# A change to a kernel

A Trainium2 kernel in raw Bass. Each change is traced through the code before it is run; then its result is given, and at the end why.

## The inputs

From the reference program:

~~~python
kernel_name = 'mk_macaron_d1_jaxref_r8_d56d55'
_drawn_inputs = setup_inputs
def setup_inputs(seed: int=0):
    np.random.seed(seed)
    _w = jnp.asarray
    def _L0_attn_setup():
        import jax, jax.numpy as jnp
        import numpy as np
        import math
        N_EMBD = 128
        N_HEAD = 16
        BLOCK_SIZE = 128
        B, T = (4, 128)
        key = jax.random.key(seed)
        ks = jax.random.split(key, 7)
        C = N_EMBD
        return {'x': jax.random.normal(ks[0], (B, T, C), dtype=jnp.float32), 'Wqk': jax.random.normal(ks[1], (C, 2 * C), dtype=jnp.float32) * 0.02, 'bqk': jnp.zeros((2 * C,), dtype=jnp.float32), 'Wgate': jax.random.normal(ks[2], (C, N_HEAD), dtype=jnp.float32) * 0.02, 'bgate': jnp.zeros((N_HEAD,), dtype=jnp.float32), 'Wproj': jax.random.normal(ks[3], (C, C), dtype=jnp.float32) * 0.02, 'bproj': jnp.zeros((C,), dtype=jnp.float32)}
    _L0_attn_in = _L0_attn_setup()
    def _L0_ffn_setup():
        import jax, jax.numpy as jnp
        import numpy as np
        B, T, D, E = (4, 128, 128, 8)
        HD = 4 * D
        key = jax.random.key(seed)
        k1, k2, k3, k4 = jax.random.split(key, 4)
        std = 0.5 * D ** (-0.5)
        bound = 3.0 ** 0.5 * std
        x = jax.random.normal(k1, (B, T, D), dtype=jnp.float32)
        router_w = jax.random.normal(k2, (E, D), dtype=jnp.float32) * 0.02
        expert_fc = jax.random.uniform(k3, (E, D, HD), dtype=jnp.float32, minval=-bound, maxval=bound)
        expert_proj = jax.random.normal(k4, (E, D, HD), dtype=jnp.float32) * 0.02
        return {'x': x, 'router_w': router_w, 'expert_fc': expert_fc, 'expert_proj': expert_proj}
    _L0_ffn_in = _L0_ffn_setup()
    _d = {'L0_attn_x': _L0_attn_in['x'], 'L0_attn_Wqk': _L0_attn_in['Wqk'], 'L0_attn_bqk': _L0_attn_in['bqk'], 'L0_attn_Wgate': _L0_attn_in['Wgate'], 'L0_attn_bgate': _L0_attn_in['bgate'], 'L0_attn_Wproj': _L0_attn_in['Wproj'], 'L0_attn_bproj': _L0_attn_in['bproj'], 'L0_ffn_router_w': _L0_ffn_in['router_w'], 'L0_ffn_expert_fc': _L0_ffn_in['expert_fc'], 'L0_ffn_expert_proj': _L0_ffn_in['expert_proj']}
    _x0 = _d['L0_attn_x']
    _d['L0_attn_x'] = jax.random.normal(jax.random.fold_in(jax.random.key(seed), 1), (8, 512, 128), dtype=_x0.dtype)
    del _x0
    return _d
def setup_inputs(seed=0):
    import zlib
    import numpy as np
    out = dict(_drawn_inputs(seed))
    spreads = {'L0_attn_bqk': (0.0, 0.8), 'L0_attn_bgate': (0.0, 0.8), 'L0_attn_bproj': (0.0, 0.1)}
    factors = {'L0_attn_Wqk': 8.0, 'L0_attn_Wgate': 8.0, 'L0_attn_Wproj': 8.0}
    for name, (base, spread) in spreads.items():
        noise = np.random.default_rng([zlib.crc32(name.encode()), seed]).standard_normal(out[name].shape)
        drawn = base * np.exp(spread * noise) if base else spread * noise
        out[name] = jnp.asarray(drawn.astype(out[name].dtype))
    for name, factor in factors.items():
        out[name] = (out[name] * factor).astype(out[name].dtype)
    return out
~~~

## The kernel

This version passes the check below. Parts that the changes do not touch are left out, as marked.

~~~python
import concourse.bass as bass
from concourse import mybir
from contextlib import ExitStack
B, T, C = 8, 512, 128
N_TILES = B * T // 128
N_HEADS, HEAD = 16, 8
WINDOWS = [max(4, 128 // 2 ** h) for h in range(N_HEADS)]
DENSE = 4
LIGHT = N_HEADS - DENSE
LC = LIGHT * HEAD
SHIFTS = 4
E, HID = 8, 512
KT = HID // 128
SEG = ((slice(0, 12), slice(12, N_TILES)), (slice(0, 20), slice(20, N_TILES)))
SEG_TILES = [[s.stop - s.start for s in segs] for segs in SEG]
MOST = max(max(n) for n in SEG_TILES)
NBS = [[n + E - 1 for n in ns] for ns in SEG_TILES]
BLOCK0 = [(0, n[0]) for n in NBS]
NB = sum(NBS[0])
SCALE = HEAD ** -0.5
EPS = 1e-5
BIG = 1e30
NP = NB // 2
CROSS = [n[0] // 2 for n in NBS]
LQ, DK, LK, GL = 0, LC, LC + DENSE * HEAD, LC + C
QKG = LC + C + N_HEADS
UNITS = 7
RG = 2
GROUPS = N_TILES // RG
LN1 = (slice(0, 6), slice(6, 12), slice(12, 22), slice(22, N_TILES))
LN2 = (slice(0, 12), slice(12, 20), slice(20, N_TILES))
LN_TILES = max(s.stop - s.start for s in (*LN1, *LN2))
OUT_BANK = (2, 6)
ROW = 2 * C + 1
NO_TOKEN = 2.0
PAD = 8
PREV = [min(w, 128) for w in WINDOWS[:DENSE]]
SCORE_AT = []
for h in range(DENSE):
    SCORE_AT.append((h // 2, 0 if h % 2 == 0 else 128 + PREV[h - 1]))
BANK_COLS = [sum(128 + PREV[h] for h in (0, 1)), sum(128 + PREV[h] for h in (2, 3))]
CONST = {"ident": 128, "below": 128, "first_of_ties": E, "block_no": max(max(n) for n in NBS), "full_blocks": MOST,
# ... lines 43 to 47 left out
CONST_COLS = _at
SOON = CONST_AT["mask_first"][0]
def macaron(nc, x_in, w_qkg, b_qkg, w_q4, w_k4, b_q4, b_k4, w_proj, b_proj, w_router, w_fc, w_out, consts, out):
    f32, bf16, i32, u32 = mybir.dt.float32, mybir.dt.bfloat16, mybir.dt.int32, mybir.dt.uint32
    ALU, ACT, AX = mybir.AluOpType, mybir.ActivationFunctionType, mybir.AxisListType
    ds = bass.ds
    ctx = ExitStack()
    with ctx:
        def sb(name, shape, dt=f32):
            return ctx.enter_context(nc.sbuf_tensor(name, shape, dt))
        def sem(name):
            return ctx.enter_context(nc.semaphore(name))
        bank = [ctx.enter_context(nc.psum_tensor(f"bank{i}", [128, 512], f32)) for i in range(8)]
        rows = sb("rows", [128, N_TILES, ROW])
        xn, x, token = rows[:, :, 0:C], rows[:, :, C:2 * C], rows[:, :, 2 * C]
        late = sb("late", [128, N_TILES * C + 2 * DENSE * 256])
        yg = late[:, 0:N_TILES * C].rearrange("p (n c) -> p n c", c=C)
        P = late[:, N_TILES * C:].rearrange("p (u h k) -> p u h k", u=2, h=DENSE)
# ... lines 66 to 69 left out
        rstd = sb("rstd", [128, N_TILES])
# ... lines 71 to 86 left out
        def const(name):
            a, b = CONST_AT[name]
            return cst[:, a:b]
# ... lines 90 to 96 left out
        before = sb("before", [128, E * MOST])
# ... lines 98 to 126 left out
        part = sb("part", [128, SHIFTS, 4, LC])
        part4 = sb("part4", [128, SHIFTS, 4, HEAD])
# ... lines 129 to 133 left out
        osh = sb("osh", [128, 4, LC])
        o4 = sb("o4", [128, 4 * HEAD])
        nmax = sb("nmax", [128, 4, DENSE])
        PT = sb("PT", [128, 2, DENSE, 2, 128])
# ... lines 138 to 147 left out
        rows_d = nc.dram_tensor("rows_d", [NB * 128, C], f32, kind="Internal")
        late_rows_d = nc.dram_tensor("late_rows_d", [NB * 128, ROW], f32, kind="Internal")
        y_d = nc.dram_tensor("y_d", [NB * 128, C], f32, kind="Internal")
        k_d = nc.dram_tensor("k_d", [PAD + B * T, LC], f32, kind="Internal")
# ... lines 152 to 165 left out
        step_s = sem("vector_step")
        xres_s = sem("residual_updated")
        cent_s = sem("rows_centred")
        sq_s = sem("squares_ready")
        var_s = sem("squares_summed")
        rstd_s = sem("spread_known")
        rt_px_s = sem("route_rows_transposed")
        rt_T_s = sem("route_transposes_copied")
        logit_s = sem("logits_ready")
        hot_s = sem("expert_choice_ready")
        rank_s = sem("ranks_ready")
        slot_s = sem("slots_ready")
        scat_s = [sem(f"rows_scattered{n}") for n in range(2)]
# ... lines 179 to 204 left out
        ptc_s = sem("dense_probs_copied")
        pv_s = sem("dense_outputs_ready")
        lprod_s = sem("light_products_ready")
        lsc_s = sem("light_scores_ready")
        lp_s = sem("light_probs_ready")
        lpart_s = sem("light_parts_ready")
        gl_s = sem("gate_logits_ready")
        ge_s = sem("gates_ready")
        gated_s = sem("gated_ready")
        gp_s = sem("gated_transposed")
        gT_s = sem("gated_copied")
        proj_s = sem("projection_ready")
        att_s = sem("attention_added")
        out_s = sem("output_stored")
        FILL = 8
        EARLY_OUT = 12
        LATE = ((0, 8), (8, NBS[1][0]), (NBS[1][0], NB))
        def placed(f, h):
            return sum(SEG_TILES[g][h] for g in range(f + 1))
        def probs_after(i, n):
            return 16 * i + 4 + 2 * n
        def batch(i):
            return slice(4 * i, 4 * i + 4)
        def len_of(tiles):
            return tiles.stop - tiles.start
        def runs(lo, hi, alone):
            cuts = sorted({lo, hi, *(c for a in alone for c in (a, a + 1) if lo <= c <= hi)})
            return list(zip(cuts, cuts[1:]))
        def ahead(i, n, k):
            i, n = i + (n + k) // UNITS, (n + k) % UNITS
            return (i, n) if i < B else None
        def unit(n):
            if n == 0:
                return 0, [(h, h * 128, 128) for h in range(DENSE)]
            t, k = (n + 1) // 2, (n - 1) % 2
            return t, [(h, SCORE_AT[h][1], 128 + PREV[h]) for h in (2 * k, 2 * k + 1)]
        block = ctx.enter_context(nc.Block())
        def normalise_batch(eng, i):
            eng.wait_ge(rstd_s, len(SEG[0]) + 1 + [4 * i < tiles.stop for tiles in LN2].index(True))
            if i:
                eng.wait_ge(a_px_s, i)
            eng.tensor_tensor(xb[:, :, :], xn[:, ds(i * 4, 4), :],
                              rstd[:, ds(i * 4, 4)].unsqueeze(2).to_broadcast([128, 4, C]), ALU.mult).then_inc(xb_s, 1)
        def light_products(eng, i, u):
            lq = qkg[:, u, :, LQ:LQ + LC]
            eng.wait_ge(ks_s[u], (i // 2 + 1) * 32 * SHIFTS)
            if i:
                eng.wait_ge(lsc_s, i)
            eng.tensor_tensor(prod4[:, :, :, :], ks4[:, u, :, :, :],
                              lq[:, :, 0:HEAD].unsqueeze(1).to_broadcast([128, SHIFTS, 4, HEAD]), ALU.mult)
            eng.tensor_tensor(prod[:, :, :, :], ks[:, u, :, :, :],
                              lq.unsqueeze(1).to_broadcast([128, SHIFTS, 4, LC]), ALU.mult).then_inc(lprod_s, 1)
        def light_parts(eng, i, u):
            eng.wait_ge(lp_s, i + 1)
            eng.tensor_tensor(part4[:, :, :, :].rearrange("p s t d -> p (s t) d"),
                              ks4[:, u, :, :, :].rearrange("p s t d -> p (s t) d"),
                              pl4[:, 0:SHIFTS, :, 0].rearrange("p s t -> p (s t)").unsqueeze(2).to_broadcast(
                                  [128, SHIFTS * 4, HEAD]), ALU.mult)
            eng.tensor_tensor(part[:, :, :, :].rearrange("p s t (h d) -> p (s t h) d", d=HEAD),
                              ks[:, u, :, :, :].rearrange("p s t (h d) -> p (s t h) d", d=HEAD),
                              pl4[:, SHIFTS:, :, :].rearrange("p s t h -> p (s t h)").unsqueeze(2).to_broadcast(
                                  [128, SHIFTS * 4 * LIGHT, HEAD]), ALU.mult).then_inc(lpart_s, 1)
        @block.sync
        def _(sp):
            for n, tiles in enumerate(LN1):
                sp.dma_start(x[:, tiles, :], x_v[:, tiles, :]).then_inc(x_in_s[n], 16)
                if n == 0:
                    sp.dma_start(cst[:, 0:SOON], consts[:, 0:SOON]).then_inc(const_s, 16)
                    sp.dma_start(wr[:, :], w_router).then_inc(route_w_s, 16)
# ... lines 274 to 282 left out
            for dst, src in ((wqkg, w_qkg), (wq4, w_q4), (wk4, w_k4), (bq4, b_q4), (bk4, b_k4), (wproj, w_proj)):
                sp.dma_start(dst[:, :], src).then_inc(att_w_s, 16)
            sp.dma_start(bqkg[:, :], b_qkg.to_broadcast([128, QKG])).then_inc(att_w_s, 16)
            sp.dma_start(bproj[:, :], b_proj.to_broadcast([128, C])).then_inc(att_w_s, 16)
            def load(f, j):
                src = late_rows_d[ds(j * 256, 256), 0:C] if f else rows_d[ds(j * 256, 256), :]
                sp.dma_start(xs[:, :, :], src.rearrange("(u p) c -> p u c", p=128)).then_inc(ld_s, 16)
            def load_late(f, k):
                if f:
                    a, b = LATE[k]
                    sp.dma_start(xid[:, a:b, :], late_rows_d[a * 128:b * 128, C:].rearrange("(n p) c -> p n c", p=128)
                                 ).then_inc(xid_s[k], 16)
            def store(f, j, v):
                if f:
                    return
                sp.wait_ge(y_s, 2 * j + v + 1)
                sp.dma_start(y_d[ds(j * 256 + v * 128, 128), :], ys[:, v, :]).then_inc(st_s[v], 16)
            def ffn(f):
                def step(j, first=False, last=False):
                    if not first:
                        store(f, j - 1, 1)
                    if not last:
                        sp.wait_ge(px_s, j + (NP * f + 2))
                        load(f, j + 2)
                    store(f, j, 0)
                sp.wait_ge(scat_s[0], 16 * placed(f, 0))
                load(f, 0)
                load_late(f, 0)
                sp.wait_ge(px_s, NP * f + 1)
                load(f, 1)
                load_late(f, 1)
                step(0, first=True)
                with sp.Fori(1, CROSS[f] - 2) as j:
                    step(j)
                sp.wait_ge(scat_s[1], 16 * placed(f, 1))
                load_late(f, 2)
                with sp.Fori(CROSS[f] - 2, NP - 2) as j:
                    step(j)
                step(NP - 2, last=True)
                step(NP - 1, last=True)
                store(f, NP - 1, 1)
# ... lines 324 to 339 left out
            for i in range(B):
                keys(i, i % 2)
                a, b = i * FILL, min((i + 1) * FILL, NB)
                if a < b:
                    sp.dma_start(late_rows_d[a * 128:b * 128, :].rearrange("(p n) c -> p n c", p=128),
                                 no_token.unsqueeze(1).to_broadcast([128, b - a, ROW])).then_inc(no_token_s, 16)
            ffn(1)
            sp.wait_ge(out_s, 16 * NB)
        @block.gpsimd
        def _(pool):
            pool.memset(yg[:, 0:NP, :], 0.0).then_inc(cleared_s, 1)
            pool.memset(ones[:, :], 1.0).then_inc(cleared_s, 1)
            pool.memset(P[:, :, :, :], 0.0).then_inc(cleared_s, 1)
            pool.memset(sc[:, :, :, :], -BIG).then_inc(cleared_s, 1)
            def scatter(f, h):
                pool.wait_ge(slot_s, 2 * f + h + 1)
                for t in range(SEG[f][h].start, SEG[f][h].stop):
                    pool.indirect_dma_start(
                        out=(late_rows_d if f else rows_d)[:, :],
                        out_offset=bass.IndirectOffsetOnAxis(ap=slot[:, t:t + 1].bitcast(u32), axis=0),
                        in_=rows[:, t, :] if f else xn[:, t, :], in_offset=None).then_inc(scat_s[h], 16)
            def put_out(blocks):
                for b in blocks:
                    pool.wait_ge(y_s, 2 * NP + b + 1)
                    pool.indirect_dma_start(
                        out=out_rows, out_offset=bass.IndirectOffsetOnAxis(ap=xid[:, b, C:C + 1].bitcast(u32), axis=0),
                        in_=xid[:, b, 0:C], in_offset=None, bounds_check=B * T - 1, oob_is_err=False).then_inc(out_s, 16)
            def gather(h):
                for v in range(2):
                    pool.wait_ge(st_s[v], 16 * (CROSS[0] + 1 if h == 0 else NP))
                for t in range(SEG[0][h].start, SEG[0][h].stop):
                    pool.indirect_dma_start(
                        out=yg[:, t, :], out_offset=None, in_=y_d[0:(BLOCK0[0][h] + NBS[0][h]) * 128, :],
                        in_offset=bass.IndirectOffsetOnAxis(ap=slot[:, t:t + 1].bitcast(u32), axis=0)
                    ).then_inc(gath_s[t // 4], 16)
            def squares(n, tiles):
                pool.wait_ge(cent_s, n + 1)
                pool.wait_ge(var_s, n)
                pool.tensor_tensor(sq[:, 0:len_of(tiles), :], xn[:, tiles, :], xn[:, tiles, :], ALU.mult).then_inc(sq_s, 1)
            def add_output_bias(n, tiles):
                pool.wait_ge(att_w_s, 16 * 8)
                pool.wait_ge(cent_s, n + 1)
                pool.tensor_tensor(x[:, tiles, :], x[:, tiles, :],
                                   bproj[:, :].unsqueeze(1).to_broadcast([128, len_of(tiles), C]), ALU.add).then_inc(bias_s, 1)
            def window(i):
                if i > 0:
                    light_products(pool, i, i % 2)
                if i + 2 < B:
                    normalise_batch(pool, i + 2)
                if i == 1:
                    squares(6, LN2[2])
                if i + 1 < B:
                    light_parts(pool, i, i % 2)
                if i == 1:
                    add_output_bias(6, slice(LN2[1].start, N_TILES))
            pool.wait_ge(zero_s, 48)
            scatter(0, 0)
            scatter(0, 1)
# ... lines 398 to 401 left out
            add_output_bias(4, LN2[0])
            for i in range(B):
                window(i)
            pool.wait_ge(no_token_s, 16 * -(-NB // FILL))
            scatter(1, 0)
            put_out(range(0, EARLY_OUT))
            scatter(1, 1)
            put_out(range(EARLY_OUT, NB))
        @block.scalar
        def _(act):
            act.preload_act_table(ACT.Exp)
            def squares(n, tiles, at=0):
                act.wait_ge(cent_s, n + 1)
                if at == 0 and n:
                    act.wait_ge(var_s, n)
                act.activation(sq[:, at:at + len_of(tiles), :], xn[:, tiles, :], ACT.Square).then_inc(sq_s, 1)
            def route_copy(f, g, banks):
                m = GROUPS * f + g
                act.wait_ge(rt_px_s, m + 1)
                if m >= 2:
                    act.wait_ge(logit_s, m - 1)
                act.activation(rT[:, m % 2, :], bank[banks[g % 2]][:, 0:RG * 128], ACT.Copy).then_inc(rt_T_s, 1)
            def copy_rows(f, j, v):
                if v == 0:
                    act.wait_ge(px_s, j + (NP * f + 1))
                act.activation(xT[:, v, :], bank[5][:, v * 128:(v + 1) * 128], ACT.Copy).then_inc(xT_s, 1)
            its_expert = [act.alloc_register(f"expert_of_block{v}") for v in range(2)]
            def load_expert(j, v):
                act.reg_load(its_expert[v], expert[0:1, ds(2 * j + v, 1)])
            def copy_weights(v):
                e = act.snap(its_expert[v], min_val=0, max_val=E - 1)
                act.activation(fcb[:, v, :], fc[:, ds(e, 1), :].rearrange("p e h -> p (e h)"), ACT.Copy)
            def squares_of(f, j, v):
                act.wait_ge(r_s, 2 * j + (2 * NP * f + v + 1))
                block_h = hT[:, v, :, :].rearrange("p k c -> p (k c)")
                act.activation(block_h, block_h, ACT.Square).then_inc(hT_s, 1)
# ... lines 438 to 447 left out
                act.wait_ge(h_s, 2 * j + (2 * NP * f + 2))
                copy_weights(1)
                copy_rows(f, j + 1, 1)
                if left > 1:
                    load_expert(j + 2, 0)
                squares_of(f, j, 1)
            def ffn(f, work):
                for v in range(2):
                    load_expert(0, v)
                    if f and v:
                        act.wait_ge(proj_s, B)
                    copy_weights(v)
                    copy_rows(f, 0, v)
                load_expert(1, 0)
                for lo, hi in runs(0, NP - 2, work):
                    for w in work.get(lo, ()):
                        w()
                    if hi > lo + 1:
                        with act.Fori(lo, hi) as j:
                            ffn_step(f, j)
                    else:
                        ffn_step(f, lo)
                ffn_step(f, NP - 2, left=1)
                ffn_step(f, NP - 1, left=0)
            def copy_batch(i):
                act.wait_ge(a_px_s, i + 1)
                act.activation(xnT[:, i % 2, :], bank[6][:, :], ACT.Copy).then_inc(a_xT_s, 1)
            def copy_queries(i, heads):
                act.wait_ge(q_s, i + 1)
                for h in heads:
                    act.activation(qT[:, i % 2, h, :], bank[7][:, :], ACT.Identity, bias=bq4s[:, h:h + 1],
                                   scale=const("head_scale")[:, h:h + 1]).then_inc(qkT_s, 1)
            def copy_keys(i):
                act.wait_ge(k_s, i + 1)
                act.activation(kT[:, i % 2, :], bank[6][:, :], ACT.Identity, bias=bk4[:, 0:1]).then_inc(qkT_s, 1)
# ... lines 483 to 502 left out
            def light_probs(i):
                act.wait_ge(lsc_s, i + 1)
                act.activation(pl[:, :], scm[:, :], ACT.Exp, scale=SCALE).then_inc(lp_s, 1)
            def gates(i):
                act.wait_ge(gl_s, i + 1)
                act.activation(ge[:, i % 2, :, :], gl[:, :, :], ACT.Exp).then_inc(ge_s, 1)
            def copy_gated(i):
                act.wait_ge(gp_s, i + 1)
                act.activation(gT, bank[6][:, :], ACT.Copy).then_inc(gT_s, 1)
# ... lines 512 to 546 left out
            act.activation(maskb[:, :], cst[:, a:b_], ACT.Copy).then_inc(masks_s, 1)
            act.wait_ge(slot_s, 1)
            act.wait_ge(ffn_w_s, 32)
            ffn(0, {CROSS[0] - 2: [lambda: act.wait_ge(slot_s, 2)]})
            act.wait_ge(att_w_s, 16 * 8)
            act.activation(bq4s[:, :], bq4[:, :], ACT.Copy, scale=SCALE).then_inc(bq_s, 1)
# ... lines 553 to 559 left out
                for n in range(UNITS):
                    slot_of(i, n)
            route_copy(1, 12, (2, 2))
            copy_gated(B - 1)
            route_copy(1, 13, (2, 2))
            act.wait_ge(slot_s, 3)
            ffn(1, {0: [lambda: squares(13, batch(B - 2))],
                    1: [lambda: squares(14, batch(B - 1), at=4), lambda: route_copy(1, 14, (2, 2))],
                    2: [lambda: route_copy(1, 15, (2, 2))],
                    CROSS[1] - 2: [lambda: act.wait_ge(slot_s, 4)]})
        @block.vector
        def _(dve):
            steps = [0]
            def step(ins):
                steps[0] += 1
                ins.then_inc(step_s, 1)
                dve.wait_ge(step_s, steps[0])
            def row_sums(tiles):
                step(nc.vector.tensor_reduce(rowsum[:, tiles], x[:, tiles, :], AX.X, ALU.add))
            def over_c(a, tiles):
                return a[:, tiles].unsqueeze(2).to_broadcast([128, tiles.stop - tiles.start, C])
            def centre(tiles, more=False):
                ins = nc.vector.scalar_tensor_tensor(xn[:, tiles, :], over_c(rowsum, tiles), -1.0 / C,
                                                     x[:, tiles, :], ALU.mult, ALU.add)
                if not more:
                    ins.then_inc(cent_s, 1)
            def sum_squares(n, tiles, at, more=False):
                dve.wait_ge(sq_s, n + 1)
                ins = nc.vector.tensor_reduce(var[:, tiles], sq[:, at:at + len_of(tiles), :], AX.X, ALU.add)
                if not more:
                    ins.then_inc(var_s, 1)
            def variance(n, tiles):
                sum_squares(n, tiles, 0)
            def root_guess(n, tiles):
                dve.wait_ge(var_s, n + 1)
                step(nc.vector.tensor_scalar(var[:, tiles], var[:, tiles], 1.0 / C, EPS, ALU.mult, ALU.add))
                step(nc.vector.tensor_scalar(rstd[:, tiles].bitcast(i32), var[:, tiles].bitcast(i32),
                                             -0.5, float(0x5f3759df), ALU.mult, ALU.add))
            def root_step(tiles, last=False):
                near = newton[:, 0:len_of(tiles)]
                step(nc.vector.tensor_tensor(near, rstd[:, tiles], rstd[:, tiles], ALU.mult))
                step(nc.vector.scalar_tensor_tensor(near, near, -0.5, var[:, tiles], ALU.mult, ALU.mult))
                root = nc.vector.scalar_tensor_tensor(rstd[:, tiles], near, 1.5, rstd[:, tiles], ALU.add, ALU.mult)
                if last:
                    root.then_inc(rstd_s, 1)
                else:
                    step(root)
            def spread(n, tiles):
                root_guess(n, tiles)
                for k in range(3):
                    root_step(tiles, last=k == 2)
            def normalise(f, r, tiles):
                dve.wait_ge(rstd_s, r)
                dve.wait_ge(rt_px_s, GROUPS * f + tiles.stop // RG)
                nc.vector.tensor_tensor(xn[:, tiles, :], xn[:, tiles, :], over_c(rstd, tiles), ALU.mult)
            def choose(f, h, b):
                k = SEG_TILES[f][h]
                logits = bank[b][:, 512 - k * E:].rearrange("p (t e) -> p t e", e=E)
                def along(ap):
                    return ap.unsqueeze(2).to_broadcast([128, k, E])
                dve.wait_ge(logit_s, GROUPS * f + SEG[f][h].stop // RG)
                step(nc.vector.tensor_reduce(top[:, 0:k], logits, AX.X, ALU.max))
                step(nc.vector.tensor_tensor(tied[:, 0:k, :], logits, along(top[:, 0:k]), ALU.is_equal))
                step(nc.vector.tensor_tensor(tied[:, 0:k, :], tied[:, 0:k, :],
                                             const("first_of_ties").unsqueeze(1).to_broadcast([128, k, E]), ALU.mult))
                step(nc.vector.tensor_reduce(top2[:, 0:k], tied[:, 0:k, :], AX.X, ALU.max))
                nc.vector.tensor_tensor(hot[:, 0:k, :], tied[:, 0:k, :], along(top2[:, 0:k]),
                                        ALU.is_equal).then_inc(hot_s, 1)
            def by_expert(a, k):
                return a[:, 0:E * k].rearrange("p (e t) -> p e t", e=E)
            def count_blocks(f, h, b):
                k = SEG_TILES[f][h]
                counts = bank[b][:, k * E:2 * k * E].rearrange("p (t e) -> p e t", e=E)
                dve.wait_ge(rank_s, 2 * f + h + 1)
                step(nc.vector.tensor_copy(by_expert(cnt, k), counts))
                step(nc.vector.tensor_tensor_scan(upto[:, 0:E * k], ones[:, 0:E * k], cnt[:, 0:E * k], 0.0, ALU.mult, ALU.add))
                step(nc.vector.tensor_tensor(before[:, 0:E * k], upto[:, 0:E * k], cnt[:, 0:E * k], ALU.subtract))
                step(nc.vector.tensor_tensor(n_tok[:, :], by_expert(upto, k)[:, :, k - 1], by_expert(before, k)[:, :, 0],
                                             ALU.subtract))
                step(nc.vector.tensor_tensor(by_expert(over, k), n_tok[:, :].unsqueeze(2).to_broadcast([128, E, k]),
                                             const("full_blocks")[:, 0:k].unsqueeze(1).to_broadcast([128, E, k]), ALU.is_gt))
                step(nc.vector.tensor_reduce(n_blk[:, :], by_expert(over, k), AX.X, ALU.add))
                step(nc.vector.tensor_tensor_scan(blk_end[:, :], ones[:, 0:E], n_blk[:, :], 0.0, ALU.mult, ALU.add))
            def place_blocks(f, h):
                k, blocks, b0 = SEG_TILES[f][h], NBS[f][h], BLOCK0[f][h]
                step(nc.vector.tensor_tensor(base[:, :], blk_end[:, :], n_blk[:, :], ALU.subtract))
                step(nc.vector.scalar_tensor_tensor(base[:, :], base[:, :], 128.0, by_expert(before, k)[:, :, 0],
                                                    ALU.mult, ALU.subtract))
                step(nc.vector.tensor_tensor(past[:, 0:blocks, :],
                                             const("block_no")[0:1, 0:blocks].unsqueeze(2).to_broadcast([1, blocks, E]),
                                             blk_end[0:1, :].unsqueeze(1).to_broadcast([1, blocks, E]), ALU.is_ge))
                step(nc.vector.tensor_reduce(expert_f[:, 0:blocks], past[:, 0:blocks, :], AX.X, ALU.add))
                step(nc.vector.tensor_scalar(expert[:, b0:b0 + blocks], expert_f[:, 0:blocks], float(E - 1), None, ALU.min))
            def place_tokens(f, h, b):
                k = SEG_TILES[f][h]
                ranks = bank[b][:, 0:k * E].rearrange("p (t e) -> p t e", e=E)
                step(nc.vector.tensor_tensor(by_expert(place, k), by_expert(before, k),
                                             base[:, :].unsqueeze(2).to_broadcast([128, E, k]), ALU.add))
                step(nc.vector.tensor_tensor(slot_e[:, 0:k, :], by_expert(place, k).rearrange("p e t -> p t e"), ranks,
                                             ALU.add))
                step(nc.vector.tensor_tensor(slot_e[:, 0:k, :], slot_e[:, 0:k, :], hot[:, 0:k, :], ALU.mult))
                step(nc.vector.tensor_reduce(slot_f[:, 0:k], slot_e[:, 0:k, :], AX.X, ALU.add))
                nc.vector.tensor_scalar(slot[:, SEG[f][h]], slot_f[:, 0:k], float(BLOCK0[f][h] * 128), None,
                                        ALU.add).then_inc(slot_s, 1)
            def relu(f, j, v):
                dve.wait_ge(h_s, 2 * j + (2 * NP * f + v + 1))
                nc.vector.tensor_scalar(hT[:, v, :, :].rearrange("p k c -> p (k c)"), bank[v][:, :], 0.0, None,
                                        ALU.max).then_inc(r_s, 1)
# ... lines 668 to 685 left out
            def ffn(f, work):
                for lo, hi in runs(0, NP, {0, 1, *work}):
                    if hi > lo + 1:
                        with dve.Fori(lo, hi) as j:
                            ffn_step(f, j)
                    else:
                        between, after = work.get(lo, ((), ()))
                        ffn_step(f, lo, lo == 0, lo == 1, between)
                        for w in after:
                            w()
                copy_out(f, NP - 1, 1)
            def residual(tiles, n):
                for g in range(tiles.start // 4, tiles.stop // 4):
                    dve.wait_ge(gath_s[g], 64)
                nc.vector.scalar_tensor_tensor(x[:, tiles, :], yg[:, tiles, :], 0.5, x[:, tiles, :],
                                               ALU.mult, ALU.add).then_inc(xres_s, 1)
                dve.wait_ge(xres_s, n)
            def add_bias(i, k):
                dve.wait_ge(qkg_p_s, 2 * i + k + 1)
                nc.vector.tensor_tensor(qkg[:, i % 2, 2 * k:2 * k + 2, :],
                                        bank[5][:, 0:2 * QKG].rearrange("p (t c) -> p t c", t=2),
                                        bqkg[:, :].unsqueeze(1).to_broadcast([128, 2, QKG]), ALU.add).then_inc(qkg_s, 1)
# ... lines 708 to 727 left out
            def light_scores(i):
                scm_s = scm[:, :].rearrange("p (s a) -> p s a", s=8)
                sc_s = sc[:, :, :, :].rearrange("p s t h -> p s (t h)")
                step(nc.vector.tensor_reduce(lmax[:, :], sc_s.rearrange("p s a -> p a s"), AX.X, ALU.max))
                nc.vector.tensor_tensor(scm_s, sc_s, lmax[:, :].unsqueeze(1).to_broadcast([128, 8, 4 * LIGHT]),
                                        ALU.subtract).then_inc(lsc_s, 1)
# ... lines 734 to 738 left out
                step(nc.vector.tensor_reduce(gmax[:, :], g, AX.X, ALU.max))
                nc.vector.tensor_tensor(gl[:, :, :], g, gmax[:, :].unsqueeze(2).to_broadcast([128, 4, N_HEADS]),
                                        ALU.subtract).then_inc(gl_s, 1)
            def over_d(a):
                return a.unsqueeze(a.ndim).to_broadcast(list(a.shape) + [HEAD])
            def light_outputs(i):
                dve.wait_ge(lpart_s, i + 1)
                nc.vector.tensor_reduce(o4[:, :], part4[:, :, :, :].rearrange("p s t d -> p (t d) s"), AX.X, ALU.add)
                nc.vector.tensor_reduce(den[:, i % 2, :, DENSE:], pl4.rearrange("p s t h -> p t h s"), AX.X, ALU.add)
                step(nc.vector.tensor_reduce(osh[:, :, :].rearrange("p t c -> p (t c)"),
                                             part[:, :, :, :].rearrange("p s t c -> p (t c) s"), AX.X, ALU.add))
                step(nc.vector.tensor_tensor(osh[:, :, 0:HEAD], osh[:, :, 0:HEAD],
                                             o4[:, :].rearrange("p (t d) -> p t d", d=HEAD), ALU.add))
            def gate(i):
                u = i % 2
                dve.wait_ge(ge_s, i + 1)
                step(nc.vector.tensor_reduce(gsum[:, :], ge[:, u, :, :], AX.X, ALU.add))
                dve.wait_ge(p_s, probs_after(i, UNITS - 1))
                step(nc.vector.tensor_tensor(dg[:, :, :], den[:, u, :, :],
                                             gsum[:, :].unsqueeze(2).to_broadcast([128, 4, N_HEADS]), ALU.mult))
                step(nc.vector.reciprocal(rc[:, :, :], dg[:, :, :]))
                step(nc.vector.tensor_tensor(fac[:, :, :], ge[:, u, :, :], rc[:, :, :], ALU.mult))
                if i:
                    dve.wait_ge(gp_s, i)
                nc.vector.tensor_tensor(gated[:, :, DENSE * HEAD:].rearrange("p t (h d) -> p t h d", d=HEAD),
                                        osh[:, :, :].rearrange("p t (h d) -> p t h d", d=HEAD),
                                        over_d(fac[:, :, DENSE:]), ALU.mult)
                dve.wait_ge(pv_s, 4 * i + 4)
                nc.vector.tensor_tensor(gated[:, :, 0:DENSE * HEAD].rearrange("p t (h d) -> p t h d", d=HEAD),
                                        bank[4][:, 0:4 * DENSE * HEAD].rearrange("p (t h d) -> p t h d", t=4, d=HEAD),
                                        over_d(fac[:, :, 0:DENSE]), ALU.mult).then_inc(gated_s, 1)
            def attended(i):
                dve.wait_ge(proj_s, i + 1)
                dve.wait_ge(bias_s, 1 if i < LN2[0].stop // 4 else 2)
                nc.vector.tensor_tensor(x[:, ds(i * 4, 4), :], bank[7][:, :].rearrange("p (t c) -> p t c", t=4),
                                        x[:, ds(i * 4, 4), :], ALU.add).then_inc(att_s, 1)
            def half_attended(i):
                dve.wait_ge(att_s, i)
# ... lines 777 to 788 left out
            def slot_of(i, n):
# ... lines 790 to 812 left out
                    light_scores(i)
                if i >= 2:
                    if n == 2:
                        variance(7 + i - 2, batch(i - 2))
                    if n == 5 and i + 1 < B:
                        spread(7 + i - 2, batch(i - 2))
                    if n == 6 and i + 1 < B:
                        normalise(1, len(SEG[0]) + len(LN2) + 1 + i - 2, batch(i - 2))
                if (i, n) in besides:
                    besides[i, n]()
            dve.wait_ge(const_s, 16)
            dve.wait_ge(cleared_s, 4)
            dve.wait_ge(x_in_s[0], 16)
            row_sums(LN1[0])
# ... lines 827 to 834 left out
            sum_squares(1, LN1[1], LN1[0].stop)
            spread(1, SEG[0][0])
            choose(0, 0, 4)
            dve.wait_ge(x_in_s[3], 16)
            row_sums(LN1[3])
            centre(LN1[3])
            normalise(0, 1, SEG[0][0])
            count_blocks(0, 0, 4)
            place_blocks(0, 0)
            place_tokens(0, 0, 4)
            variance(2, LN1[2])
            variance(3, LN1[3])
            spread(3, SEG[0][1])
            choose(0, 1, 3)
            normalise(0, 2, SEG[0][1])
            count_blocks(0, 1, 3)
            place_blocks(0, 1)
            place_tokens(0, 1, 3)
            def add_early(i):
                return lambda: residual(batch(i), i + 1)
            def sum_early(i):
                return lambda: row_sums(batch(i))
            def centre_early(i):
                return lambda: centre(batch(i), more=i < 2)
            def squares_early(i):
                return lambda: sum_squares(4, batch(i), 4 * i, more=i < 2)
            def root_early(last=False):
                return lambda: root_step(LN2[0], last)
            ffn(0, {NP - 8: ([add_early(0)], [add_early(1)]),
# ... lines 864 to 890 left out
            row_sums(batch(B - 1))
            centre(batch(B - 1))
            def late_loaded(k):
                return lambda: dve.wait_ge(xid_s[k], 16)
            def root_late(last_step=False):
                return lambda: root_step(last, last_step)
            ffn(1, {0: ([late_loaded(0)], [lambda: sum_squares(13, batch(B - 2), 0)]),
                    1: ((), [lambda: sum_squares(14, batch(B - 1), 4)]),
                    2: ([lambda: root_guess(14, last)], [root_late()]),
                    3: ([root_late()], [lambda: choose(1, 1, 2)]),
                    LATE[1][0] // 2: ([root_late(True), late_loaded(1)], [lambda: normalise(1, len(SEG[0]) + len(LN2) + B - 2, last)]),
                    5: ((), [lambda: count_blocks(1, 1, 2)]),
                    6: ([lambda: place_blocks(1, 1)], [lambda: place_tokens(1, 1, 2)]),
                    CROSS[1]: ([late_loaded(2)], ())})
        @block.tensor
        def _(pe):
            def route_turn(f, g, banks):
                m = GROUPS * f + g
                if f == 0:
                    pe.wait_ge(cent_s, 1 + [RG * g < tiles.stop for tiles in LN1].index(True))
                else:
                    pe.wait_ge(cent_s, len(LN1) + len(LN2) + 1 + RG * g // 4)
                if f == 1 and RG * g == SEG[1][1].start:
                    pe.wait_ge(slot_s, 3)
                if m > 1:
                    pe.wait_ge(rt_T_s, m - (banks[0] != banks[1]))
                for k in range(RG):
                    mm = pe.transpose(bank[banks[g % 2]][:, k * 128:(k + 1) * 128], xn[:, RG * g + k, :], ident)
                mm.then_inc(rt_px_s, 1)
            def route_logits(f, g, b):
                m = GROUPS * f + g
                tiles = SEG[f][RG * g >= SEG[f][1].start]
                pe.wait_ge(rt_T_s, m + 1)
                for k in range(RG):
                    at = 512 - (tiles.stop - RG * g - k) * E
                    mm = pe.matmul(bank[b][:, at:at + E], rT[:, m % 2, k * 128:(k + 1) * 128], wr[:, :],
                                   start=True, stop=True)
                mm.then_inc(logit_s, 1)
            def rank(f, h, b):
                pe.wait_ge(hot_s, 2 * f + h + 1)
                cols = SEG_TILES[f][h] * E
                choice = hot[:, 0:SEG_TILES[f][h], :].rearrange("p t e -> p (t e)")
                pe.matmul(bank[b][:, 0:cols], const("below"), choice, start=True, stop=True)
                pe.matmul(bank[b][:, cols:2 * cols], ones[:, 0:128], choice, start=True, stop=True).then_inc(rank_s, 1)
            def turn_rows(f, j):
                pe.wait_ge(ld_s, (j + (NP * f + 1)) * 16)
                for v in range(2):
                    mm = pe.transpose(bank[5][:, v * 128:(v + 1) * 128], xs[:, v, :], ident)
                mm.then_inc(px_s, 1)
# ... lines 940 to 963 left out
            def ffn(f, work):
                pe.wait_ge(ffn_w_s, 32)
                turn_rows(f, 0)
                ffn_step(f, 0, first=True)
                for lo, hi in runs(1, NP - 1, work):
                    for w in work.get(lo, ()):
                        w()
                    if hi > lo + 1:
                        with pe.Fori(lo, hi) as j:
                            ffn_step(f, j)
                    else:
                        ffn_step(f, lo)
                for w in work.get(NP - 1, ()):
                    w()
                ffn_step(f, NP - 1, last=True)
                second_products(f, NP - 1, 1)
# ... lines 980 to 986 left out
            def dense_queries(i):
                pe.wait_ge(a_xT_s, i + 1)
                if i >= 3:
                    pe.wait_ge(att_s, i - 2)
                pe.matmul(bank[7][:, :], wq4[:, :], xnT[:, i % 2, :], start=True, stop=True).then_inc(q_s, 1)
            def dense_keys(i):
                pe.matmul(bank[6][:, :], wk4[:, :], xnT[:, i % 2, :], start=True, stop=True).then_inc(k_s, 1)
# ... lines 994 to 1042 left out
            def turn_gated(i):
                pe.wait_ge(gated_s, i + 1)
                pe.wait_ge(qkT_s, (DENSE + 1) * min(i + 3, B))
                for t in range(4):
                    mm = pe.transpose(bank[6][:, t * 128:(t + 1) * 128], gated[:, t, :], ident)
                mm.then_inc(gp_s, 1)
            def project(i):
                pe.wait_ge(gT_s, i + 1)
                for t in range(4):
                    mm = pe.matmul(bank[7][:, t * 128:(t + 1) * 128], gT[:, t * 128:(t + 1) * 128], wproj[:, :],
                                   start=True, stop=True)
                mm.then_inc(proj_s, 1)
# ... lines 1055 to 1117 left out
            route_logits(1, 12, 2)
            route_turn(1, 13, (2, 2))
            project(B - 1)
            route_logits(1, 13, 2)
            def last_added():
                pe.wait_ge(att_s, B)
            ffn(1, {1: [last_added, lambda: route_turn(1, 14, (2, 2))],
                    2: [lambda: route_logits(1, 14, 2), lambda: route_turn(1, 15, (2, 2))],
                    3: [lambda: route_logits(1, 15, 2)],
                    5: [lambda: rank(1, 1, 2)]})
def kernel(**inputs):
    import numpy as np
    import concourse.bacc as bacc
    from concourse import mybir as mb
    from concourse.bass_utils import run_bass_kernel_spmd as run
    a = {k.split("_", 1)[1]: np.ascontiguousarray(v) for k, v in inputs.items()}
    wqk, bqk = a["attn_Wqk"], a["attn_bqk"]
    def spread_heads(w):
        z = np.zeros((w.shape[0], 32 - HEAD), w.dtype)
        return np.concatenate([p for h in range(DENSE) for p in (w[:, h * HEAD:(h + 1) * HEAD], z)], axis=1)
    p = np.arange(128)
    key = np.arange(-128, 128)
    lag = p[:, None] - key[None, :]
    off = [np.where((lag >= 0) & (lag < w), 0.0, -BIG) for w in WINDOWS[:DENSE]]
    o = np.arange(7, -1, -1)
    light = np.where(p[:, None, None] < o[None, :, None], -BIG, np.zeros((128, 8, LIGHT)))
    consts = {
        "ident": np.eye(128), "below": np.triu(np.ones((128, 128)), 1),
        "mask_first": np.concatenate([m[:, 128:] for m in off], axis=1),
        "mask_rest": np.concatenate([m[:, 128 - v:] for m, v in zip(off, PREV)], axis=1),
        "light_mask": light.reshape(128, -1),
        "first_of_ties": np.tile(np.arange(E, 0, -1), (128, 1)),
        "block_no": np.tile(np.arange(max(max(n) for n in NBS)), (128, 1)),
        "full_blocks": np.tile(128 * np.arange(MOST), (128, 1)),
        "token": p[:, None] + 128 * np.arange(N_TILES)[None, :],
        "head_scale": SCALE * (p[:, None] // 32 == np.arange(DENSE)[None, :]),
    }
    consts = np.concatenate([consts[n] for n in CONST], axis=1).astype(np.float32)
    no_bias = np.zeros(HEAD, bqk.dtype)
    b_q4 = np.concatenate([spread_heads(np.concatenate([bqk[h * HEAD:(h + 1) * HEAD] if g == h else no_bias
                                                        for g in range(DENSE)])[None, :]).reshape(128, 1)
                           for h in range(DENSE)], axis=1)
    arrays = {
        "x": a["attn_x"],
        "w_qkg": np.concatenate([wqk[:, DENSE * HEAD:], a["attn_Wgate"]], axis=1),
        "b_qkg": np.concatenate([bqk[DENSE * HEAD:], a["attn_bgate"]])[None, :],
        "w_q4": spread_heads(wqk[:, :C]), "w_k4": spread_heads(wqk[:, C:]),
        "b_q4": b_q4, "b_k4": spread_heads(bqk[None, C:]).reshape(128, 1),
        "w_proj": a["attn_Wproj"], "b_proj": a["attn_bproj"][None, :],
        "w_router": a["ffn_router_w"].T, "w_fc": a["ffn_expert_fc"],
        "w_out": a["ffn_expert_proj"].transpose(0, 2, 1), "consts": consts,
    }
    arrays = {k: np.ascontiguousarray(v) for k, v in arrays.items()}
    nc = bacc.Bacc("TRN2", target_bir_lowering=False, num_devices=1)
    args = [nc.dram_tensor(f"in_{n}", v.shape, mb.dt.from_np(v.dtype), kind="ExternalInput").ap() for n, v in arrays.items()]
    out = nc.dram_tensor("out_rows", (B, T, C), mb.dt.float32, kind="ExternalOutput").ap()
    macaron(nc, *args, out)
    r = run(nc, [{f"in_{n}": v for n, v in arrays.items()}], core_ids=[0])
    return r.results[0]["out_rows"]
~~~

## The check

Each version is built for the chip and then run in the instruction-level simulator with its race detector on. The run must end, and the outputs must be finite and agree with the reference within bounds. A version can fail by a data race, a semaphore race, a deadlock, NaN or inf, wrong values, a read of memory that it has not written, or a refusal by the build. The simulator fills memory that was never written with NaN and refuses most reads of bytes that still belong to an earlier tile. The race detector takes semaphore waits and drains, with what follows from them, as order. Queue order serves between TensorE's matmuls and transposes, except in the row-tile case below; on another engine it does not order a compute instruction's write after an earlier compute instruction's read, whatever the distance. It also counts as data races, when nothing orders them, two engines on one PSUM bank and 32-partition quadrant, reads included; two matmuls from different row tiles of one tiling mode into one bank and quadrant; and two Pool instructions in which different Q7 cores both read or both write the same 16 partitions, the cores being counted from each operand's start partition. A wait on an engine's compute instruction covers its earlier compute instructions. Most reads of SBUF or PSUM bytes last written under another tensor's name are refused, padding included.

## Change 1, to the kernel above

~~~diff
--- before.py
+++ after.py
@@ -208,6 +208,7 @@
         lsc_s = sem("light_scores_ready")
         lp_s = sem("light_probs_ready")
         lpart_s = sem("light_parts_ready")
+        losh_s = sem("light_outputs_summed")
         gl_s = sem("gate_logits_ready")
         ge_s = sem("gates_ready")
         gated_s = sem("gated_ready")
@@ -217,7 +218,7 @@
         att_s = sem("attention_added")
         out_s = sem("output_stored")
         FILL = 8
-        EARLY_OUT = 12
+        EARLY_OUT = 6
         LATE = ((0, 8), (8, NBS[1][0]), (NBS[1][0], NB))
         def placed(f, h):
             return sum(SEG_TILES[g][h] for g in range(f + 1))
@@ -264,6 +265,17 @@
                               ks[:, u, :, :, :].rearrange("p s t (h d) -> p (s t h) d", d=HEAD),
                               pl4[:, SHIFTS:, :, :].rearrange("p s t h -> p (s t h)").unsqueeze(2).to_broadcast(
                                   [128, SHIFTS * 4 * LIGHT, HEAD]), ALU.mult).then_inc(lpart_s, 1)
+            eng.wait_ge(lpart_s, 2 * i + 1)
+            eng.tensor_tensor(part[:, 0:2, :, :], part[:, 0:2, :, :], part[:, 2:4, :, :], ALU.add).then_inc(lpart_s, 1)
+            eng.wait_ge(lpart_s, 2 * i + 2)
+            if i:
+                eng.wait_ge(gated_s, i)
+            eng.tensor_tensor(osh[:, :, :], part[:, 0, :, :], part[:, 1, :, :], ALU.add).then_inc(losh_s, 1)
+        def normalise(eng, f, r, tiles):
+            eng.wait_ge(rstd_s, r)
+            eng.wait_ge(rt_px_s, GROUPS * f + tiles.stop // RG)
+            eng.tensor_tensor(xn[:, tiles, :], xn[:, tiles, :],
+                              rstd[:, tiles].unsqueeze(2).to_broadcast([128, len_of(tiles), C]), ALU.mult)
         @block.sync
         def _(sp):
             for n, tiles in enumerate(LN1):
@@ -388,6 +400,8 @@
                     normalise_batch(pool, i + 2)
                 if i == 1:
                     squares(6, LN2[2])
+                if i >= 3:
+                    normalise(pool, 1, len(SEG[0]) + len(LN2) + 1 + i - 3, batch(i - 3))
                 if i + 1 < B:
                     light_parts(pool, i, i % 2)
                 if i == 1:
@@ -405,6 +419,7 @@
             pool.wait_ge(no_token_s, 16 * -(-NB // FILL))
             scatter(1, 0)
             put_out(range(0, EARLY_OUT))
+            normalise(pool, 1, len(SEG[0]) + len(LN2) + 1 + SEG[1][0].stop // 4, SEG[1][1])
             scatter(1, 1)
             put_out(range(EARLY_OUT, NB))
         @block.scalar
@@ -451,14 +466,17 @@
                 if left > 1:
                     load_expert(j + 2, 0)
                 squares_of(f, j, 1)
-            def ffn(f, work):
+            def ffn(f, work, before=()):
                 for v in range(2):
                     load_expert(0, v)
                     if f and v:
                         act.wait_ge(proj_s, B)
                     copy_weights(v)
+                load_expert(1, 0)
+                for w in before:
+                    w()
+                for v in range(2):
                     copy_rows(f, 0, v)
-                load_expert(1, 0)
                 for lo, hi in runs(0, NP - 2, work):
                     for w in work.get(lo, ()):
                         w()
@@ -563,10 +581,9 @@
             copy_gated(B - 1)
             route_copy(1, 13, (2, 2))
             act.wait_ge(slot_s, 3)
-            ffn(1, {0: [lambda: squares(13, batch(B - 2))],
-                    1: [lambda: squares(14, batch(B - 1), at=4), lambda: route_copy(1, 14, (2, 2))],
-                    2: [lambda: route_copy(1, 15, (2, 2))],
-                    CROSS[1] - 2: [lambda: act.wait_ge(slot_s, 4)]})
+            ffn(1, {0: [lambda: squares(13, batch(B - 2)), lambda: squares(14, batch(B - 1), at=4)],
+                    CROSS[1] - 2: [lambda: act.wait_ge(slot_s, 4)]},
+                before=[lambda: route_copy(1, 14, (2, 4)), lambda: route_copy(1, 15, (2, 4))])
         @block.vector
         def _(dve):
             steps = [0]
@@ -608,10 +625,6 @@
                 root_guess(n, tiles)
                 for k in range(3):
                     root_step(tiles, last=k == 2)
-            def normalise(f, r, tiles):
-                dve.wait_ge(rstd_s, r)
-                dve.wait_ge(rt_px_s, GROUPS * f + tiles.stop // RG)
-                nc.vector.tensor_tensor(xn[:, tiles, :], xn[:, tiles, :], over_c(rstd, tiles), ALU.mult)
             def choose(f, h, b):
                 k = SEG_TILES[f][h]
                 logits = bank[b][:, 512 - k * E:].rearrange("p (t e) -> p t e", e=E)
@@ -742,11 +755,9 @@
             def over_d(a):
                 return a.unsqueeze(a.ndim).to_broadcast(list(a.shape) + [HEAD])
             def light_outputs(i):
-                dve.wait_ge(lpart_s, i + 1)
-                nc.vector.tensor_reduce(o4[:, :], part4[:, :, :, :].rearrange("p s t d -> p (t d) s"), AX.X, ALU.add)
+                dve.wait_ge(losh_s, i + 1)
+                step(nc.vector.tensor_reduce(o4[:, :], part4[:, :, :, :].rearrange("p s t d -> p (t d) s"), AX.X, ALU.add))
                 nc.vector.tensor_reduce(den[:, i % 2, :, DENSE:], pl4.rearrange("p s t h -> p t h s"), AX.X, ALU.add)
-                step(nc.vector.tensor_reduce(osh[:, :, :].rearrange("p t c -> p (t c)"),
-                                             part[:, :, :, :].rearrange("p s t c -> p (t c) s"), AX.X, ALU.add))
                 step(nc.vector.tensor_tensor(osh[:, :, 0:HEAD], osh[:, :, 0:HEAD],
                                              o4[:, :].rearrange("p (t d) -> p t d", d=HEAD), ALU.add))
             def gate(i):
@@ -816,8 +827,6 @@
                         variance(7 + i - 2, batch(i - 2))
                     if n == 5 and i + 1 < B:
                         spread(7 + i - 2, batch(i - 2))
-                    if n == 6 and i + 1 < B:
-                        normalise(1, len(SEG[0]) + len(LN2) + 1 + i - 2, batch(i - 2))
                 if (i, n) in besides:
                     besides[i, n]()
             dve.wait_ge(const_s, 16)
@@ -838,7 +847,7 @@
             dve.wait_ge(x_in_s[3], 16)
             row_sums(LN1[3])
             centre(LN1[3])
-            normalise(0, 1, SEG[0][0])
+            normalise(nc.vector, 0, 1, SEG[0][0])
             count_blocks(0, 0, 4)
             place_blocks(0, 0)
             place_tokens(0, 0, 4)
@@ -846,7 +855,7 @@
             variance(3, LN1[3])
             spread(3, SEG[0][1])
             choose(0, 1, 3)
-            normalise(0, 2, SEG[0][1])
+            normalise(nc.vector, 0, 2, SEG[0][1])
             count_blocks(0, 1, 3)
             place_blocks(0, 1)
             place_tokens(0, 1, 3)
@@ -894,13 +903,12 @@
                 return lambda: dve.wait_ge(xid_s[k], 16)
             def root_late(last_step=False):
                 return lambda: root_step(last, last_step)
+            choose(1, 1, 2)
             ffn(1, {0: ([late_loaded(0)], [lambda: sum_squares(13, batch(B - 2), 0)]),
-                    1: ((), [lambda: sum_squares(14, batch(B - 1), 4)]),
-                    2: ([lambda: root_guess(14, last)], [root_late()]),
-                    3: ([root_late()], [lambda: choose(1, 1, 2)]),
-                    LATE[1][0] // 2: ([root_late(True), late_loaded(1)], [lambda: normalise(1, len(SEG[0]) + len(LN2) + B - 2, last)]),
-                    5: ((), [lambda: count_blocks(1, 1, 2)]),
-                    6: ([lambda: place_blocks(1, 1)], [lambda: place_tokens(1, 1, 2)]),
+                    1: ([lambda: sum_squares(14, batch(B - 1), 4)], [lambda: root_guess(14, last), root_late()]),
+                    2: ([root_late()], [root_late(True)]),
+                    3: ([lambda: count_blocks(1, 1, 2)], [lambda: place_blocks(1, 1)]),
+                    LATE[1][0] // 2: ([late_loaded(1), lambda: place_tokens(1, 1, 2)], ()),
                     CROSS[1]: ([late_loaded(2)], ())})
         @block.tensor
         def _(pe):
@@ -1121,10 +1129,12 @@
             route_logits(1, 13, 2)
             def last_added():
                 pe.wait_ge(att_s, B)
-            ffn(1, {1: [last_added, lambda: route_turn(1, 14, (2, 2))],
-                    2: [lambda: route_logits(1, 14, 2), lambda: route_turn(1, 15, (2, 2))],
-                    3: [lambda: route_logits(1, 15, 2)],
-                    5: [lambda: rank(1, 1, 2)]})
+            for g in (14, 15):
+                route_turn(1, g, (2, 4))
+            for g in (14, 15):
+                route_logits(1, g, 2)
+            last_added()
+            ffn(1, {1: [lambda: rank(1, 1, 2)]})
 def kernel(**inputs):
     import numpy as np
     import concourse.bacc as bacc
~~~

### Trace

1. The hunks, in order.
 - New semaphore `losh_s`.
 - `EARLY_OUT` 12 → 6.
 - `light_parts` gains two adds: `part` halves in place (second `lpart_s` increment), then `osh` (`losh_s`).
 - `normalise` moves to block scope with an `eng` argument; it touches `xn`, `rstd`, `rstd_s`, `rt_px_s`.
 - Pool `window(i)` calls `normalise` on `batch(i - 3)` for i ≥ 3. Pool also normalises `SEG[1][1]` between `put_out` and `scatter(1, 1)`.
 - ACT `ffn` gains `before`; route copies 14 and 15 go ahead of `copy_rows`, through banks 2 and 4. `squares` 13 and 14 both run at step 0.
 - DVE loses its `normalise`; `light_outputs` waits on `losh_s` and no longer sums `osh`; `choose(1, 1, 2)` moves ahead of `ffn(1)`, and the root and placement steps shift earlier.
 - PE turns and scores groups 14 and 15 before `ffn(1)`; `rank(1, 1, 2)` runs at step 1.

2. `lpart_s` counts. Each `light_parts(i)` now adds 2. At i=0 the waits are 1 and 2; at i=3, 7 and 8; at i=7, 15 and 16. These equal exactly what has been incremented by then. The unincremented `part4` multiply precedes the `part` multiply on the same engine, so the wait covers it. DVE no longer waits on `lpart_s`. `losh_s` reaches i+1 and `light_outputs` waits for i+1.

3. Can `osh` be overwritten while `gate(i-1)` reads it? The new write follows `eng.wait_ge(gated_s, i)`. The `gated_s` increment is on the second `gated` product, after the product that reads `osh`, so it covers that read. DVE then updates `osh[:, :, 0:HEAD]` after `losh_s`, and `o4` is stepped first. The final batch's call and the slot positions are in left-out lines (`slot_of`), so nothing is claimed about them.

4. Can `part` of batch i+1 be written while the `osh` add of batch i still reads it? The next write waits `lp_s` ≥ i+2, which needs `lsc_s` ≥ i+2. `light_outputs(i)` waits `losh_s` ≥ i+1. Its place relative to `light_scores(i+1)` is unseen, though `pl` has the same reuse. No fault shows in printed lines.

5. Normalise thresholds. At window 3, batch 0: `rstd_s` ≥ 2+3+1+0 = 6 and `rt_px_s` ≥ 16+2 = 18. At window 7, batch 4: 10 and 26. The last call, tiles 20 to 31: `rstd_s` ≥ 2+3+1+5 = 11 and `rt_px_s` ≥ 32. The spreads number 2 for the first norm, 3 for LN2, 5 in slots (i = 2..6) and 1 late, which is 11. Every level is reached. The five windows cover tiles 0 to 19, which is `SEG[1][0]`, so every tile is normalised once.

6. Deadlock through the moved normalise? Window i needs `spread` from DVE slot (i-1, 5), and Pool has issued `light_products(i)` and all of window i-1 by then. At the end, `put_out(range(0, 6))` needs `y_s` for six blocks. DVE step 4 onward needs `xid_s[1]`, loaded after `scat_s[0]`, not after `scatter(1, 1)`. `place_tokens(1, 1, 2)` depends on `rank_s` 4 and not on Pool's last normalise or `scatter(1, 1)`. No cycle appears in the printed lines; `ffn_step` is partly left out.

7. PE route turns. m=30 waits `rt_T_s` ≥ 29, weaker than before. Could the transpose into bank 2 meet ACT still copying group 13 from bank 2? `route_logits(1, 13, 2)` sits before it on PE and waits `rt_T_s` ≥ 30, which closes that. m=31 writes bank 4, last read by `gate(7)`. `project(7)` waited on `gT_s`, which follows `gated_s`, so that read is finished. ACT copy 31 waits `logit_s` ≥ 30, already issued by PE. Logits 14 into bank 2 wait `rt_T_s` ≥ 31, after copy 14. `choose` waits `logit_s` 32, and `rank` waits `hot_s` 4.

8. DVE late work. `squares(14, at=4)` writes a different part of `sq` from `squares(13)`. `sum_squares(14)` waits `sq_s` 15, `root_guess(14)` waits `var_s` 15, and three `root_step` calls follow. `count_blocks` at step 3 waits `rank_s` 4, supplied by PE at step 1. `slot_s` 4 arrives at step 4.

9. Who reads what Pool now writes? `scatter` reads `in_=rows[:, t, :]`, and `xn` is `rows[:, :, 0:C]`. Its only wait is `pool.wait_ge(slot_s, 2 * f + h + 1)`. In the old version DVE normalised those tiles before the DVE instruction that incremented `slot_s`, so the wait covered the write. Now the write is `eng.tensor_tensor(xn[:, tiles, :], ...)` on Pool, with no `then_inc`.

10. Could a later Pool increment cover it? For batches 0 to 3 (windows 3 to 6), `light_parts` follows in the window, and its waited `lpart_s` increments cover the earlier normalise. In window 7, `i + 1 < B` is false, `i + 2 < B` is false, and `light_products` comes before the normalise. Nothing on Pool after batch 4's normalise carries a waited increment before `scatter(1, 0)`: `no_token_s` comes from SP transfers and `slot_s` 3 from DVE.

11. The second place is barer. `normalise(pool, 1, ..., SEG[1][1])` is followed directly by `scatter(1, 1)`, whose `slot_s` ≥ 4 comes from DVE `place_tokens`. That chain waits on logits and ranks, never on this write. The indirect DMA for tile 20 then reads `rows[:, 20, 0:128]` with no completion of the multiply established.

12. Does Pool queue order suffice? The Trainium skill's GPSIMD page states that completion gates whoever waits on the instruction's semaphore and does not hold back the next Pool instruction, since each core runs on by itself. The descriptors come from two cores while eight cores write the 128 partitions, and the reading is done by DMA engines. The check counts semaphore waits and drains as order, and neither is present.

13. Forecast. Counts, banks and the earlier route work close. The fault that should be met is the unordered pair of a Pool write of `xn` and the scatter DMA's read of the same `rows` bytes, first for tiles 16 to 19 and again for tiles 20 to 31. It holds on every schedule, because no increment exists. What remains uncertain is whether the detector credits Pool order for a DMA read after a Pool write. A data race is expected.

Verdict before the run: it fails with a data race (chance of passing: 17 in 100).

### Result

The version failed with a data race.

~~~text
RaceCondition: Single-core race (core 0)
READ(rows) without proper synchronization with prior op WRITE(rows) which is Pool instruction #131, but this READ is only synchronized with Pool instructions through #128. The current op is SDMA packets on SWDGE queue 0 (qPoolDynamic) engines 0,1,2,3,4,5,6,7,8,9,10,11,12,13,14,15 (#80 on engine 0).
Prior Instruction I-661 :  PL TensorTensor wait:S[route_rows_transposed]>=26 out=[dt.float32@rows_set+4112:[[8224, 128], [257, 4], [1, 128]]] in=[dt.float32@rows_set+4112:[[8224, 128], [257, 4], [1, 128]], dt.float32@rstd_set+16:[[32, 128], [1, 4], [0, 128]]] op=AluOpType.mult 
Current Instruction I-714 :  PL DMACopy out=[dt.float32@late_rows_d_set:[[257, 5888], [1, 257]]] in=[dt.float32@rows_set+4112:[[8224, 128], [1, 257]], dt.uint32@slot_set+16:[[32, 128], [1, 1]], R[Pool_last_index_712]] queue=qPoolDynamic mode=Copy oob_is_err=True cce_op=AluOpType.bypass single_packet=False ant_dge_precooked=False  update:S[rows_scattered0]+=16
~~~

## Trying a fix

Steps 9 to 11 found this fault. Pool instruction #131 (I-661, route_rows_transposed>=26) is window 7's normalise; offset 4112 is 16 * 257, tile 16, which I-714 scatters on rows_scattered0. Pool order is credited only through #128. The `SEG[1][1]` call before `scatter(1, 1)` needs the same completion wait.

~~~diff
--- before.py
+++ after.py
@@ -210,4 +210,5 @@
         lpart_s = sem("light_parts_ready")
         losh_s = sem("light_outputs_summed")
+        normed_s = sem("late_rows_normalised")
         gl_s = sem("gate_logits_ready")
         ge_s = sem("gates_ready")
@@ -275,5 +276,5 @@
             eng.wait_ge(rstd_s, r)
             eng.wait_ge(rt_px_s, GROUPS * f + tiles.stop // RG)
-            eng.tensor_tensor(xn[:, tiles, :], xn[:, tiles, :],
+            return eng.tensor_tensor(xn[:, tiles, :], xn[:, tiles, :],
                               rstd[:, tiles].unsqueeze(2).to_broadcast([128, len_of(tiles), C]), ALU.mult)
         @block.sync
@@ -402,5 +403,5 @@
                     squares(6, LN2[2])
                 if i >= 3:
-                    normalise(pool, 1, len(SEG[0]) + len(LN2) + 1 + i - 3, batch(i - 3))
+                    normalise(pool, 1, len(SEG[0]) + len(LN2) + 1 + i - 3, batch(i - 3)).then_inc(normed_s, 1)
                 if i + 1 < B:
                     light_parts(pool, i, i % 2)
@@ -418,7 +419,9 @@
                 window(i)
             pool.wait_ge(no_token_s, 16 * -(-NB // FILL))
+            pool.wait_ge(normed_s, B - 3)
             scatter(1, 0)
             put_out(range(0, EARLY_OUT))
-            normalise(pool, 1, len(SEG[0]) + len(LN2) + 1 + SEG[1][0].stop // 4, SEG[1][1])
+            normalise(pool, 1, len(SEG[0]) + len(LN2) + 1 + SEG[1][0].stop // 4, SEG[1][1]).then_inc(normed_s, 1)
+            pool.wait_ge(normed_s, B - 2)
             scatter(1, 1)
             put_out(range(EARLY_OUT, NB))
~~~

Windows 3 to 7 give five increments, equal to `B - 3`, and the last normalise gives the sixth, equal to `B - 2`. Each wait stands before its scatter and counts only Pool instructions already issued, so it cannot deadlock. The two DVE calls ignore the returned instruction. The remaining risk is a second fault hidden behind the first, in the moved late routing or in the DVE call of `light_parts`, whose slot is left out. Chance of passing: 81 in 100.

The patched version passed the check.

The run confirms that ordering both Pool multiplies before their scatters removes the reported race and that no second fault follows in the simulator; the patched version was not run on a chip. The patch cures the fault and keeps Pool's scaling. It gives up only the overlap of each multiply with the scatter behind it. The second wait, at `B - 2`, was tested only together with the first, so alone it is not proven.

## Why change 1 failed

The check's rule decides: only semaphore waits, drains and what follows from them order a DMA's read after a Pool write, and a wait on an engine's compute instruction covers its earlier compute instructions. Before the change Vector normalised those rows ahead of its own `slot_s` increment, so the scatter's wait covered the multiply.

The GPSIMD page says that completion gates waiters on the semaphore; whether unscaled rows could be scattered on a chip was not run.

The trace in hindsight. The forecast was right. Steps 9 and 10 decided it, and both hold: they found `scatter` guarded by `slot_s` only and named batch 4's multiply in window 7 as uncovered. Step 5's thresholds of 10 and 26 and its total of 11 recount correctly. One clause of step 2 is too broad: "DVE no longer waits on `lpart_s`" holds for `light_outputs`, but Pool skips `light_parts(7)`, so the engine that runs it, in left-out lines, takes its two `lpart_s` waits.

Step 13's doubt, whether Pool order is credited for a DMA read after a Pool write, is settled: it is not. Step 11's second pair, tiles 20 to 31 before `scatter(1, 1)`, was not reached by the failing run; the patched version covers it by waiting for `normed_s` 6. Step 2's values for i=7 and steps 3, 4 and 6 rest partly on left-out lines in `slot_of` and `ffn_step`.

To carry over. When a producer is moved to another engine, find each consumer whose only wait was a later increment from the old engine. Check too that a Pool write is ordered by a semaphore wait or a drain, or by what follows from one, before a DMA issued from Pool reads it.
